# A change to a kernel

A Trainium2 kernel in raw Bass. Each change is traced through the code before it is run; then its result is given, and at the end why.

## The inputs

The reference program's inputs, by name, type and shape:

~~~text
x: float32 [8, 128, 512]
ctx_4096: float32 [8, 128, 512]
mask_BxSxS2_bk0: bool [8, 128, 128]
L0_xattn_position_bias: float32 [32, 128, 128]
L0_xattn_ln_weight: float32 [512]
L0_xattn_w_q: float32 [4096, 512]
L0_xattn_w_k: float32 [4096, 512]
L0_xattn_w_v: float32 [4096, 512]
L0_xattn_w_out: float32 [512, 4096]
L0_ffn_weight: float32 [512, 512]
L0_ffn_bias: float32 [512]
L0_ffn_gate_w: float32 [8, 512]
L0_ffn_in_channel_scale: float32 [8, 512]
L0_ffn_out_channel_scale: float32 [8, 512]
~~~

## The kernel

This version passes the check below. Parts that the changes do not touch are left out, as marked.

~~~python
from contextlib import ExitStack
import concourse.bass as bass
from concourse import mybir
F32 = mybir.dt.float32
F32R = mybir.dt.float32r
BF16 = mybir.dt.bfloat16
ALU = mybir.AluOpType
ACT = mybir.ActivationFunctionType
AX = mybir.AxisListType
P = 128
B = 8
D = 512
DC = D // P
NH = 32
HALF = B // 2
HT = HALF * P
VG = D // P
NG = NH // VG
NPAIR = NH // 2
NVG = NG // 2
E = 8
EPS = 1e-5
STACK = 64
# ... lines 24 to 28 left out
SLOT = {1: 0, 6: 1, 2: 2, 5: 3, 7: 4, 4: 5, 3: 6}
PART = {1: 0, 6: 1, 2: 1, 5: 2, 7: 2, 4: 3, 3: 3}
PARTS = (slice(0, 1), slice(1, 3), slice(3, 5), slice(5, 7))
# ... lines 32 to 44 left out
GROUPS = groups()
NKV = 2 * NPAIR
LAST = NPAIR - 1
SPLIT = NH - 4
UNITS = [(h, half) for h in range(SPLIT) for half in range(2)] + [(h, half) for half in range(2) for h in range(SPLIT, NH)]
# ... lines 50 to 52 left out
def schedule():
# ... lines 54 to 136 left out
    steps = [("WARM",), ("WS", 0), *[("WX", 0, part) for part in range(4)], ("WL", 1, 0), ("WL", 1, 1), ("VL", 0), ("WS", 1),
# ... lines 138 to 140 left out
    for k in range(at[QUERIES[1]] + 1):
# ... lines 142 to 145 left out
        if k == 1:
            new = {2: 6, 4: 2, 6: 5}
            old = {1: 3, 3: 4}
        for slot in range(7):
            if slot in new:
                steps += product(k, new[slot])
# ... lines 152 to 165 stand in the diff
    for p in range(SPLIT // 2):
        j = 4 * p
        n = q + p + 2
        prod = {i: product(n, i) for i in SLOT}
        m = NPAIR + p + 2
        load, sums = [], []
        if n + 1 < len(GROUPS):
            load = [("WL", m + 1, 0), ("WL", m + 1, 1)]
            sums = [("WS", m + 1), ("WX", m + 1, 0)]
        if p == 0:
            first = q + 1
            steps += slot(j, product(first, 7) + prod[1], product(first, 3), [], [("WX", m, 2)])
            steps += slot(j + 1, prod[6] + product(first, 4), prod[2], [("WO", p)], [("WX", m, 3)])
        else:
            o = p - 1
            steps += slot(j, outs(o, 3, 4), prod[1], outs(o, 5), [("WX", m, 1)])
            steps += slot(j + 1, outs(o, 6) + prod[6], outs(o, 7), prod[2] + [("WO", p)], [("WX", m, 2), ("WX", m, 3)])
        steps += slot(j + 2, prod[5] + prod[7], prod[3], [], [("WOL", p + 1), *load])
        steps += slot(j + 3, prod[4] + outs(p, 0), outs(p, 1), outs(p, 2), [("KV", p + 2), *sums])
# ... lines 185 to 204 stand in the diff
    group_at = {group: n for n, group in enumerate(GROUPS)}
    def count(*kinds):
        found = [step for step in steps if step[0] in kinds]
        assert len(set(found)) == len(found)
        return {step: n + 1 for n, step in enumerate(found)}
    nth_product = {step[1:]: n for step, n in count("P").items()}
    assert len(nth_product) == 7 * len(GROUPS)
    nth_act_read = count("E1", "C11")
    nth_dve_read = count("E6", "E65", "C22", "C12", "C21")
    nth_out = {step[1:]: n for step, n in count("OUT").items()}
# ... lines 215 to 218 left out
    for kind in ("S", "EXP", "N", "T", "PV", "BM"):
        assert [step[1] for step in count(kind)] == list(range(len(UNITS)))
    unit_at = {unit: j for j, unit in enumerate(UNITS)}
    with ExitStack() as ctx:
# ... lines 223 to 226 left out
        def sem(name):
            return ctx.enter_context(nc.semaphore(name))
# ... lines 229 to 233 left out
        ring = sb("ring", [P, 3, 4, 512], F32)
# ... lines 235 to 239 left out
        stats, mean_var = sb("stats", [P, B, 6], F32), sb("mean_var", [P, B, 2], F32)
        var_eps, std, rstd = sb("var_eps", [P, B], F32), sb("std", [P, B], F32), sb("rstd", [P, B], F32)
        ms, ms_eps = sb("ms", [P, B], F32), sb("ms_eps", [P, B], F32)
        rms, rrms = sb("rms", [P, B], F32), sb("rrms", [P, B], F32)
        res_scale, res_shift = sb("res_scale", [P, B], F32), sb("res_shift", [P, B], F32)
        logit_neg_max = sb("logit_neg_max", [P, B], F32)
        exps_sum, exps_inv = sb("exps_sum", [P, B], F32), sb("exps_inv", [P, B], F32)
        with ExitStack() as first:
# ... lines 248 to 251 left out
            early = sb("early", [P, 8, 512], F32, first)
        x_hi, x_lo = sb("x_hi", [P, 7, 2, 512], F32R), sb("x_lo", [P, 7, 2, 512], F32R)
# ... lines 254 to 256 left out
        o_hi, o_lo = sb("o_hi", [P, 2, B * P], F32R), sb("o_lo", [P, 2, B * P], F32R)
# ... lines 258 to 262 left out
        gate_sb, exps = sb("gate_sb", [P, DC, E], F32), sb("exps", [P, B, E], F32)
        gap = sb("gap", [P, 12 * 256 - 3 * D - B * STACK - DC * E - B * E], F32)
        bias_mask = sb("bias_mask", [P, 2, HALF, P], F32)
        acc = sb("acc", [P, B, D], F32)
        k_tiles, v_tiles = [k_first, k_second], [v_first, v_second]
        c_raw = early[:].rearrange("p (b c) t -> p b c t", c=2)
        c_sums = big_stage[:, 4:6]
        x_tiles, hs_tile, h_tiles, lnw_bc = early[:, 0:4], early[:, 4], early[:, 5:7], early[:, 7]
        mask_words = early[:, 6, 0:B * P // 4].bitcast(mybir.dt.uint32)
        mask_u8 = early[:, 6, 0:B * P // 4].bitcast(mybir.dt.uint8).rearrange("p (b k) -> p b k", k=P)
        scaled_hi = x_hi[:, 0:4].rearrange("p b c t -> p b (c t)")
        scaled_lo = x_lo[:, 0:4].rearrange("p b c t -> p b (c t)")
        sign_w = x_hi[:, 4:6].rearrange("p b c t -> p (b c) t")
        routing_t = x_hi[0:STACK, 6, 0].rearrange("p (a t) -> p a t", a=2)
        scales_split = x_lo[0:STACK, 4]
        ffn_raw = w_stage[:].rearrange("p (c h) t -> p c (h t)", h=2)
# ... lines 279 to 286 stand in the diff
        s_bank = [bank("s0"), bank("s1")]
        t_bank, o_bank = bank("t"), bank("o")
        x_bank = [t_bank, o_bank]
        d_w, d_big, d_ctx = [sem("d_w0"), sem("d_w1")], sem("d_big"), [sem(f"d_ctx{n}") for n in range(4)]
        d_save = [sem(f"d_save{n}") for n in range(3)]
        d_x, d_lnw, d_mask = [sem(f"d_x{n}") for n in range(4)], sem("d_lnw"), sem("d_mask")
        d_acc = sem("d_acc")
        d_k, d_v = [sem("d_k0"), sem("d_k1")], [sem("d_v0"), sem("d_v1")]
        d_bias, d_wo = [sem("d_bias0"), sem("d_bias1")], sem("d_wo")
        d_ffn_w, d_ffn_small, d_out = sem("d_ffn_w"), sem("d_ffn_small"), sem("d_out")
        pe_warm, pe_prod, pe_x, pe_s, pe_t = [sem(n) for n in ("pe_warm", "pe_prod", "pe_x", "pe_s", "pe_t")]
        pe_pv, pe_out, pe_nt, pe_gate, pe_rt = [sem(n) for n in ("pe_pv", "pe_out", "pe_nt", "pe_gate", "pe_rt")]
        pe_scale, pe_ffn, pe_os = sem("pe_scale"), sem("pe_ffn"), sem("pe_os")
        a_read, a_whi, a_vhi, a_chi, a_xhi = sem("a_read"), sem("a_whi"), sem("a_vhi"), sem("a_chi"), sem("a_xhi")
# ... lines 301 to 319 stand in the diff
            if p == SPLIT // 2 + 1:
                return x_lo[:, 5], x_lo[:, 6]
            return wo_hi[:], wo_lo[:]
        def ffn_bank(i):
            return proj_bank[i % 2] if i < HALF else s_bank[i % 2]
        def gate_bank(p):
            return proj_bank[p] if p < 2 else t_bank
        def in_scale_bank(p, k):
            return proj_bank[k] if p == 0 else (o_bank, s_bank[1])[k]
        def walk(parts):
            for step in steps:
                if step[0] in parts:
                    parts[step[0]](*step[1:])
        def banks_of(n):
            if n >= NKV + 2:
# ... lines 335 to 340 left out
        def weights_of(n):
            kind, *index = GROUPS[n]
# ... lines 343 to 345 left out
        def low_done(m, part):
            if m < ON_POOL:
                return v_wlo, nth_split[m, part]
            return g_wlo, nth_split[m, part] - 4 * ON_POOL
        def own_tail(m, part):
            return part == 3 and m < NPAIR and m % 2 == 1
        def split_tiles(m, part):
            if own_tail(m, part):
                return tail_hi[:], tail_lo[:]
# ... lines 355 to 360 stand in the diff
            return max(unit_at[2 * p + k, half] for k in range(2) for half in range(2)) + 1
        CTX_SOURCE = {1: c_raw[:, 0], 2: c_raw[:, 1], 3: c_raw[:, 3], 7: c_sums[:, 0], 5: c_sums[:, 1], 6: c_raw[:, 2],
                      4: c_sums[:, 0]}
        X_SOURCE = {1: big_stage[:, 0], 2: big_stage[:, 1], 3: big_stage[:, 3], 7: big_stage[:, 5], 5: big_stage[:, 4],
                    6: big_stage[:, 2], 4: big_stage[:, 5]}
# ... lines 366 to 468 left out
        def _(pool):
# ... lines 470 to 473 left out
            def pair_sums(m):
                for row in range(2):
                    pool.wait_ge(d_w[row], 16 * (m + 1))
                pool.tensor_tensor(w_stage[:, 4], w_stage[:, 0], w_stage[:, 5], ALU.subtract).then_inc(g_wsum, 1)
                pool.wait_ge(g_wsum, 4 * m + 1)
                pool.tensor_tensor(w_stage[:, 1], w_stage[:, 6], w_stage[:, 4], ALU.subtract).then_inc(g_wsum, 1)
                pool.tensor_tensor(w_stage[:, 3], w_stage[:, 5], w_stage[:, 6], ALU.add).then_inc(g_wsum, 1)
                pool.wait_ge(g_wsum, 4 * m + 2)
                pool.tensor_tensor(w_stage[:, 7], w_stage[:, 2], w_stage[:, 1], ALU.subtract).then_inc(g_wsum, 1)
            def query_weights_low(m, part):
                if m < ON_POOL:
                    return
                hi, lo = split_tiles(m, part)
                pool.wait_ge(a_whi, nth_split[m, part])
                pool.tensor_tensor(lo, w_stage[:, STAGED[part]], hi.bitcast(F32), ALU.subtract).then_inc(g_wlo, 1)
            def bias_and_mask(j):
                half, i = UNITS[j][1], bias_of(j)
                pool.wait_ge(d_bias[i % 2], 16 * (i // 2 + 1))
                if j < 2:
                    pool.wait_ge(v_mask, 2)
                    pool.wait_ge(pe_prod, last_of(group_with(NPAIR - 1)))
                else:
                    pool.wait_ge(v_score, j - 1)
                pool.tensor_tensor(bias_mask[:, j % 2], bias_raw[:, i % 2][:, None, :].to_broadcast([P, HALF, P]),
                                   mask_neg[:, halves[half], :], ALU.add).then_inc(g_bm, 1)
            def output_weights_low(p):
                hi, lo = output_tiles(p)
                pool.wait_ge(a_wo_hi, p + 1)
                pool.tensor_tensor(lo, wo_raw[:], hi.bitcast(F32), ALU.subtract).then_inc(g_wo_lo, 1)
            def clear():
                pool.wait_ge(pe_prod, max(last_of(n) for n in range(NKV)))
                pool.memset(scales_raw[:], 0.0).then_inc(g_clear, 1)
                pool.memset(routing[:], 0.0).then_inc(g_clear, 1)
# ... lines 507 to 514 stand in the diff
                pool.wait_ge(v_prod, i + 1)
# ... lines 516 to 522 stand in the diff
                act.wait_ge(pe_prod, nth_product[n, 1])
                if n >= 3 and n - 3 < NKV:
                    act.wait_ge(d_save[n % 3], 64 * (n // 3))
                elif n >= 3:
                    act.wait_ge(pe_s, last_score(n - 3 - NKV))
                act.activation(ring[:, n % 3, 0], banks_of(n)[0][:], ACT.Copy).then_inc(a_read, 1)
            def c11(n):
                act.wait_ge(pe_prod, nth_product[n, 2])
                act.activation(ring[:, n % 3, RESULT["C11"]], banks_of(n)[0][:], ACT.Copy).then_inc(a_read, 1)
            def weights_high(m, part):
                hi, _ = split_tiles(m, part)
                if part == 0:
                    act.wait_ge(d_w[0], 16 * (m + 1))
                else:
                    act.wait_ge(g_wsum, 4 * m + {1: 2, 2: 3, 3: 4}[part])
                before = m - 2 if part == 3 and m < NPAIR else m - 1
                if part == 3 and m == NPAIR:
                    before = m - 2
                if before >= 0:
                    for i in SLOT:
                        if PART[i] == part:
                            act.wait_ge(pe_prod, nth_product[group_with(before), i])
                act.activation(hi, w_stage[:, STAGED[part]], ACT.Copy).then_inc(a_whi, 1)
            def values_high(g, i):
# ... lines 547 to 552 left out
                if g:
                    act.wait_ge(pe_prod, nth_product[group_at["V", g - 1, HALF - 1], i])
                act.activation(v_hi[:, SLOT[i]], V_SOURCE[i], ACT.Copy).then_inc(a_vhi, 1)
            def ctx_high(i):
# ... lines 557 to 559 left out
                    act.wait_ge(v_csum, {7: 1, 5: 2, 6: 3, 4: 4}[i])
                act.activation(c_hi[:, SLOT[i]], CTX_SOURCE[i], ACT.Copy).then_inc(a_chi, 1)
            def root(to, frm, half, ready):
                act.wait_ge(ready, half + 1)
                act.activation(to[:, halves[half]], frm[:, halves[half]], ACT.Sqrt).then_inc(a_sqrt, 1)
            def layer_roots(half):
# ... lines 566 to 573 stand in the diff
                    act.wait_ge(v_vlo, 7 * NVG)
                half, t = divmod(i, HALF)
                act.activation(big_stage[:, 2 * half:2 * half + 2, :, t * P:(t + 1) * P].rearrange("p b c t -> p (b c) t"),
                               x_bank[i % 2][:].rearrange("p (c t) -> p c t", c=DC), ACT.Copy).then_inc(a_xt, 1)
            def x_high(i):
                if i in (1, 2, 3):
                    act.wait_ge(a_xt, B)
                else:
                    act.wait_ge(v_xsum, {7: 1, 5: 2, 6: 3, 4: 4}[i])
                act.wait_ge(pe_prod, nth_product[group_at["V", NVG - 1, HALF - 1], i])
                act.activation(x_hi[:, SLOT[i]], X_SOURCE[i], ACT.Copy).then_inc(a_xhi, 1)
            def exponentials(j):
                act.wait_ge(v_max, j + 1)
                for b in range(HALF):
                    col = j % 2 * HALF + b
                    last = act.activation(probs[:, j % 2, b, :], probs[:, j % 2, b, :], ACT.Exp,
                                          bias=neg_max[:, col:col + 1], accum_out=row_sum[:, col:col + 1])
                last.then_inc(a_exp, 1)
            def transposed(j):
                act.wait_ge(pe_t, j + 1)
                if j >= 2:
                    act.wait_ge(pe_pv, j - 1)
                act.activation(probs_t[:, j % 2, :], t_bank[:], ACT.Copy).then_inc(a_pt, 1)
# ... lines 597 to 605 stand in the diff
                    act.wait_ge(pe_prod, 7 * len(GROUPS))
# ... lines 607 to 615 stand in the diff
                act.wait_ge(v_rmax, p + 1)
                for i in (2 * p, 2 * p + 1):
                    last = act.activation(exps[:, i, :], gate_bank(p)[:, i % 2 * E:i % 2 * E + E], ACT.Exp,
                                          bias=logit_neg_max[:, i:i + 1], accum_out=exps_sum[:, i:i + 1])
                last.then_inc(a_rexp, 1)
            def routing_transposed(p):
                act.wait_ge(pe_rt, p + 1)
                if p >= 2:
                    act.wait_ge(pe_scale, 2 * (p - 1))
                    act.wait_ge(pe_os, 2 * (p - 1))
# ... lines 626 to 631 stand in the diff
                                   ACT.Copy).then_inc(a_yhi, 1)
            def out_scale(i):
                act.wait_ge(pe_os, i + 1)
                if i >= 4:
                    act.wait_ge(v_prod, i - 3)
# ... lines 637 to 643 stand in the diff
            chain = [0]
            def link(instruction):
                chain[0] += 1
                instruction.then_inc(v_chain, 1)
                dve.wait_ge(v_chain, chain[0])
            def e6(n):
                dve.wait_ge(pe_prod, nth_product[n, 6])
                dve.wait_ge(*read_done("E1", n))
                dve.tensor_tensor(ring[:, n % 3, 2], banks_of(n)[1][:], ring[:, n % 3, 0], ALU.add).then_inc(v_read, 1)
            def e65(n):
                dve.wait_ge(pe_prod, nth_product[n, 5])
                dve.tensor_tensor(ring[:, n % 3, 3], banks_of(n)[1][:], ring[:, n % 3, 0], ALU.add).then_inc(v_read, 1)
            def c22(n):
                dve.wait_ge(pe_prod, nth_product[n, 7])
                dve.wait_ge(*read_done("E65", n))
                dve.tensor_tensor(ring[:, n % 3, 3], banks_of(n)[0][:], ring[:, n % 3, 3], ALU.add).then_inc(v_read, 1)
            def c12(n):
                dve.wait_ge(pe_prod, nth_product[n, 3])
                dve.tensor_tensor(ring[:, n % 3, 0], banks_of(n)[1][:], ring[:, n % 3, 0], ALU.add).then_inc(v_read, 1)
            def c21(n):
                dve.wait_ge(pe_prod, nth_product[n, 4])
                dve.wait_ge(*read_done("E6", n))
                dve.tensor_tensor(ring[:, n % 3, 2], banks_of(n)[0][:], ring[:, n % 3, 2], ALU.add).then_inc(v_read, 1)
            def key_weights_low(m, part):
                if m >= ON_POOL:
                    return
                hi, lo = split_tiles(m, part)
                dve.wait_ge(a_whi, nth_split[m, part])
                dve.tensor_tensor(lo, w_stage[:, STAGED[part]], hi.bitcast(F32), ALU.subtract).then_inc(v_wlo, 1)
            def values_low(g, i):
                dve.wait_ge(a_vhi, nth_value_split[g, i])
                dve.tensor_tensor(v_lo[:, SLOT[i]], V_SOURCE[i], v_hi[:, SLOT[i]].bitcast(F32), ALU.subtract).then_inc(v_vlo, 1)
# ... lines 676 to 720 left out
            def variances(half, ready):
                for i in range(B)[halves[half]]:
                    last = dve.bn_aggr(mean_var[:, i, :], stats[:, i, :])
                link(last)
                dve.tensor_scalar(var_eps[:, halves[half]], mean_var[:, halves[half], 1], EPS, None, ALU.add).then_inc(ready, 1)
            def input_statistics(half):
                for i in range(B)[halves[half]]:
                    dve.wait_ge(d_x[i % HALF], 16 * (half + 1))
                    last = dve.bn_stats(stats[:, i, :], x_tiles[:, i % HALF, :])
                link(last)
                variances(half, v_var)
            def mean_squares(half):
                tiles = halves[half]
# ... lines 734 to 738 left out
            def rms_reciprocals(half):
                dve.wait_ge(a_sqrt, ROOTS["rms", half])
                tiles = halves[half]
# ... lines 742 to 747 left out
            def normed(i):
# ... lines 749 to 757 left out
                dve.scalar_tensor_tensor(out=h_tiles[:, i % 2, :], in0=hs_tile, scalar=rrms[:, i:i + 1],
                                         in1=lnw_bc, op0=ALU.mult, op1=ALU.mult).then_inc(v_h, 1)
            def x_low(i):
                dve.wait_ge(a_xhi, nth_x_split[i])
                dve.tensor_tensor(x_lo[:, SLOT[i]], X_SOURCE[i], x_hi[:, SLOT[i]].bitcast(F32), ALU.subtract).then_inc(v_xlo, 1)
            def residual(i):
                dve.wait_ge(d_acc, 16 * (i // HALF + 1))
                dve.wait_ge(v_res, 4)
                dve.tensor_scalar(acc[:, i, :], acc[:, i, :], res_scale[:, i:i + 1], res_shift[:, i:i + 1],
                                  ALU.mult, ALU.add).then_inc(v_start, 1)
            def masks():
                dve.wait_ge(d_mask, 16)
                dve.tensor_scalar(mask_neg[:], mask_u8, -1.0, MASKED, ALU.add, ALU.mult).then_inc(v_mask, 1)
                dve.tensor_reduce(row_valid[:], mask_u8, axis=AX.X, op=ALU.max).then_inc(v_mask, 1)
            def scores(j):
                dve.wait_ge(pe_s, j + 1)
# ... lines 774 to 779 left out
                dve.tensor_tensor(probs[:, j % 2], s_bank[j % 2][:].rearrange("p (b k) -> p b k", b=HALF),
                                  bias_mask[:, j % 2], ALU.add).then_inc(v_score, 1)
                dve.wait_ge(v_score, j + 1)
                dve.tensor_reduce(neg_max[:, halves[j % 2]], probs[:, j % 2], axis=AX.X, op=ALU.max, negate=True).then_inc(v_max, 1)
            def normalise(j):
                cols = halves[j % 2]
                dve.wait_ge(a_exp, j + 1)
                link(dve.reciprocal(inv_sum[:, cols], row_sum[:, cols]))
                link(dve.tensor_tensor(inv_sum[:, cols], inv_sum[:, cols], row_valid[:, halves[UNITS[j][1]]], ALU.mult))
                dve.tensor_tensor(probs[:, j % 2], probs[:, j % 2], inv_sum[:, cols, None].to_broadcast([P, HALF, P]),
                                  ALU.mult).then_inc(v_probs, 1)
# ... lines 791 to 799 stand in the diff
                if p:
                    dve.wait_ge(v_acc, nth_out[p - 1, b])
# ... lines 802 to 832 stand in the diff
                low = slice(32, 32 + E)
                dve.tensor_tensor(scales_split[low], scales_raw[low], scales_split[low].bitcast(F32),
                                  ALU.subtract).then_inc(v_scales, 1)
            def logit_maxima(p):
                pair = slice(2 * p, 2 * p + 2)
                dve.wait_ge(pe_gate, p + 1)
                dve.tensor_reduce(logit_neg_max[:, pair], gate_bank(p)[:, 0:2 * E].rearrange("p (t e) -> p t e", t=2), axis=AX.X,
                                  op=ALU.max, negate=True).then_inc(v_rmax, 1)
            def route(p):
                pair = slice(2 * p, 2 * p + 2)
                dve.wait_ge(a_rexp, p + 1)
                if p == 0:
                    dve.wait_ge(g_clear, 2)
                link(dve.reciprocal(exps_inv[:, pair], exps_sum[:, pair]))
                for i in (2 * p, 2 * p + 1):
                    high = routing[:, i, :].rearrange("p (a r) -> p a r", a=2)[:, :, 0:E]
                    last = dve.tensor_scalar(high.bitcast(F32R), exps[:, i, None, :].to_broadcast([P, 2, E]), exps_inv[:, i:i + 1],
                                             None, ALU.mult)
                link(last)
                for i in (2 * p, 2 * p + 1):
                    last = dve.scalar_tensor_tensor(out=routing[:, i, E:2 * E], in0=exps[:, i, :], scalar=exps_inv[:, i:i + 1],
                                                    in1=routing[:, i, 0:E], op0=ALU.mult, op1=ALU.subtract)
                last.then_inc(v_routing, 1)
            def scale_tiles(p):
                pair = slice(2 * p % 4, 2 * p % 4 + 2)
                for k in range(2):
                    dve.wait_ge(pe_scale, 2 * p + k + 1)
# ... lines 860 to 866 stand in the diff
                                      ALU.mult).then_inc(v_y, 1)
# ... lines 868 to 873 stand in the diff
                                      scaled_hi[:, chunks, toks].bitcast(F32), ALU.subtract).then_inc(v_ylo, 1)
            def scale_product(i):
                dve.wait_ge(pe_ffn, i + 1)
                dve.wait_ge(a_os, i + 1)
                if i >= 2:
                    dve.wait_ge(g_res, i - 1)
                dve.tensor_tensor(res_tiles[:, i % 2, :], proj_bank[i % 2][:], out_scale_tiles[:, i % 4, :],
                                  ALU.mult).then_inc(v_prod, 1)
                if i == B - 1:
                    dve.wait_ge(v_prod, B)
                    dve.wait_ge(g_xb, B)
                    dve.tensor_tensor(acc[:, i, :], acc[:, i, :], res_tiles[:, i % 2, :], ALU.add).then_inc(v_last_res, 1)
            walk({"E6": e6, "E65": e65, "C22": c22, "C12": c12, "C21": c21, "WX": key_weights_low, "VX": values_low,
# ... lines 887 to 893 stand in the diff
            freed = {}
            def take(bank_tensor):
                if bank_tensor.name in freed:
                    pe.wait_ge(*freed[bank_tensor.name])
                return bank_tensor
            def read_by(bank_tensor, semaphore, value):
                freed[bank_tensor.name] = (semaphore, value)
            def both(pair, *index):
                return pair[0][index], pair[1][index]
            everything = slice(None)
            def three(to, pairs, done, first=True):
                for n, ((left_hi, left_lo), (right_hi, right_lo)) in enumerate(pairs):
                    pe.matmul(to[:], left_hi, right_hi, start=first and n == 0, stop=False, skip_group_check=True)
                    pe.matmul(to[:], left_lo, right_hi, start=False, stop=False, skip_group_check=True)
                    last = pe.matmul(to[:], left_hi, right_lo, start=False, stop=n == len(pairs) - 1, skip_group_check=True)
                last.then_inc(done, 1)
            def product(n, i):
# ... lines 911 to 915 left out
                if kind == "V":
                    if index[1] == 0:
                        pe.wait_ge(v_vlo, nth_value_split[index[0], i])
                    toks = slice(index[1] * P, (index[1] + 1) * P)
                    pairs = [(both(acts, everything, SLOT[i], c, toks), both((v_hi, v_lo), everything, SLOT[i], c)) for c in range(2)]
                else:
# ... lines 922 to 924 left out
                    slot = SLOT[i] - PARTS[PART[i]].start
# ... lines 926 to 929 left out
            def warm_up():
                pe.wait_ge(g_ident, 1)
                for _ in range(WARM_UP):
                    last = pe.transpose(s_bank[0][:, 0:P], ident[:], ident[:])
                last.then_inc(pe_warm, 1)
                pe.wait_ge(pe_warm, 1)
            def transpose_tile(to, tile, done):
                for c in range(DC):
                    last = pe.transpose(to[:, c * P:(c + 1) * P], tile[:, c * P:(c + 1) * P], ident[:])
# ... lines 939 to 943 left out
            def score(j):
# ... lines 945 to 951 left out
                for b in range(HALF):
                    keys = k_tiles[p % 2][:, i, half * HT + b * P:half * HT + (b + 1) * P]
                    last = pe.matmul(to[:, b * P:(b + 1) * P], queries[:, b * P:(b + 1) * P], keys, start=True, stop=True)
                last.then_inc(pe_s, 1)
                read_by(to, v_score, j + 1)
            def transpose_probs(j):
                pe.wait_ge(v_probs, j + 1)
                to = take(t_bank)
                for b in range(HALF):
                    last = pe.transpose(to[:, b * P:(b + 1) * P], probs[:, j % 2, b, :], ident[:])
                last.then_inc(pe_t, 1)
                read_by(to, a_pt, j + 1)
            def probs_times_values(j):
                h, half = UNITS[j]
# ... lines 966 to 968 left out
                to = take(o_bank)
                for b in range(HALF):
                    last = pe.matmul(to[:, b * P:(b + 1) * P], v_tiles[p % 2][:, half * HALF + b, i * P:(i + 1) * P],
                                     probs_t[:, j % 2, b * P:(b + 1) * P], start=True, stop=True)
                last.then_inc(pe_pv, 1)
# ... lines 974 to 989 stand in the diff
                if p == 0:
                    pe.wait_ge(d_ffn_small, 80)
                to = take(gate_bank(p))
                for i in (2 * p, 2 * p + 1):
                    pe.wait_ge(a_nt, i + 1)
                    for c in range(DC):
                        last = pe.matmul(to[:, i % 2 * E:i % 2 * E + E], nt_tiles[:, i % 4, c * P:(c + 1) * P], gate_sb[:, c, :],
                                         start=c == 0, stop=c == DC - 1)
                last.then_inc(pe_gate, 1)
                read_by(to, a_rexp, p + 1)
            def transpose_routing(p):
                pe.wait_ge(v_routing, p + 1)
                to = take(s_bank[0])
                for i in (2 * p, 2 * p + 1):
                    last = pe.transpose(to[0:STACK, i % 2 * P:(i % 2 + 1) * P], routing[:, i, :], ident[:])
                last.then_inc(pe_rt, 1)
                read_by(to, a_rt, p + 1)
            def routed_scales(p):
# ... lines 1008 to 1010 left out
                for k in range(2):
                    to = take(in_scale_bank(p, k))
                    for c in (2 * k, 2 * k + 1):
                        last = pe.matmul(to[:, c % 2 * 2 * P:(c % 2 + 1) * 2 * P], scales_split[:, 0, c * P:(c + 1) * P],
                                         routing_t[:, p % 2, :], start=True, stop=True)
                    last.then_inc(pe_scale, 1)
                    read_by(to, v_y, 2 * p + k + 1)
            def routed_out_scale(i):
                to = take(out_bank[1])
                pe.matmul(to[:], routing_t[:, i // 2 % 2, i % 2 * P:(i % 2 + 1) * P], scales_split[:, 1, :], start=True,
                          stop=True).then_inc(pe_os, 1)
# ... lines 1022 to 1033 stand in the diff
                read_by(to, v_prod, i + 1)
            walk({"WARM": warm_up, "P": product, "X": transpose_x, "S": score, "T": transpose_probs,
                  "PV": probs_times_values, "OUT": output, "TX": ffn_transpose, "G": router, "RT": transpose_routing,
                  "R": routed_scales, "OS": routed_out_scale, "M": ffn_product})
def kernel(**inputs):
    import numpy as np
# ... lines 1040 to 1042 left out
    per_head = lambda w: w.reshape(NH, P, DC, P).transpose(0, 3, 2, 1)
    laid = {
        "x": a["x"],
        "ctx_t": a["ctx_4096"].reshape(2, HT, DC, P).transpose(0, 3, 2, 1),
# ... lines 1047 to 1066 left out
~~~

## The check

Each version is built for the chip and then run in the instruction-level simulator with its race detector on. The run must end, and the outputs must be finite and agree with the reference within bounds. A version can fail by a data race, a semaphore race, a deadlock, NaN or inf, wrong values, a read of memory that it has not written, or a refusal by the build. The simulator fills memory that was never written with NaN and refuses most reads of bytes that still belong to an earlier tile.

## Change 1, to the kernel above

~~~diff
--- before.py
+++ after.py
@@ -152,14 +152,19 @@
             if slot in old:
                 steps += product(k - 1, old[slot])
             steps += beside.get((k, slot), [])
-    def slot(j, early, middle, late, extra=()):
-        nxt = [("S", j + 1), ("EXP", j + 1)] if j + 1 < len(UNITS) else []
+    def slot(j, early, middle, late, extra=(), copy_first=False):
+        nxt = [("S", j + 1)] if j + 1 < len(UNITS) else []
+        exps = [("EXP", j + 1)] if j + 1 < len(UNITS) else []
         norm = [("N", j + 1)] if j + 1 < len(UNITS) else []
         bias = [("BM", j + 2)] if j + 2 < len(UNITS) else []
         load = []
         if 1 <= bias_of(j + 2) < len(BIASES) - 2 and bias_of(j + 2) != bias_of(j + 3):
             load = [("BL", bias_of(j + 2) + 2)]
-        return [*nxt, *early, *bias, *load, ("T", j), *middle, *norm, *extra, ("PV", j), *late]
+        if copy_first:
+            return [*nxt, *early, ("T", j), *exps, *bias, *load, *middle, *norm, *extra, ("PV", j), *late]
+        return [*nxt, *exps, *early, *bias, *load, ("T", j), *middle, *norm, *extra, ("PV", j), *late]
+    def swift(j, early, middle, late):
+        return slot(j, early, middle, late, copy_first=True)
     def outs(p, *which):
         return [("OUT", p, b) for b in which]
     q = at[QUERIES[0]]
@@ -185,20 +190,20 @@
     j = 2 * SPLIT
     a, b, c = SPLIT // 2 - 1, SPLIT // 2, SPLIT // 2 + 1
     steps += [("FW",)]
-    steps += slot(j, outs(a, 3), outs(a, 4), [], [("WO", b), ("SIGN", 0), ("WOL", c)])
-    steps += slot(j + 1, [], outs(a, 5), [], [("SIGN", 1), ("WO", c)])
-    steps += slot(j + 2, outs(b, 0), outs(b, 1, 2, 3), [], [("SIGN", 2)])
-    steps += slot(j + 3, outs(a, 6), outs(a, 7), [], [("SIGN", 3), ("SCALES",)])
-    steps += slot(j + 4, [], outs(c, 0, 1), [], [])
-    steps += slot(j + 5, outs(c, 2), outs(c, 3), [], [("ST", 0), ("ST", 1)])
-    steps += slot(j + 6, outs(b, 4, 5) + [("ST", 2), ("ST", 3), ("LN2", 0)], outs(b, 6, 7), [("NT", 2), ("NT", 3)], [("NT", 0), ("NT", 1)])
-    steps += slot(j + 7, [("TX", 0), ("TX", 1)], [("TX", 2), ("TX", 3)], [("G", 0), ("G", 1)])
-    steps += [*outs(c, 4), ("ST", 4), ("ROUTE", 0), *outs(c, 5), ("RT", 0), ("RTC", 0), ("ST", 5), ("ROUTE", 1), *outs(c, 6), ("ST", 6),
-              ("R", 0), ("RT", 1), ("RTC", 1), *outs(c, 7), ("ST", 7), ("LN2", 1), ("Y", 0), ("R", 1), ("YL", 0), ("OS", 0), ("OS", 1),
-              ("NT", 4), ("NT", 5), ("M", 0), ("TX", 4), ("TX", 5), ("Y", 1), ("NT", 6), ("NT", 7), ("M", 1), ("G", 2), ("YL", 1),
-              ("TX", 6), ("TX", 7), ("ROUTE", 2), ("OS", 2), ("M", 2), ("G", 3), ("RT", 2), ("RTC", 2), ("ROUTE", 3), ("OS", 3), ("R", 2),
-              ("M", 3), ("RT", 3), ("RTC", 3), ("Y", 2), ("YL", 2), ("OS", 4), ("R", 3), ("OS", 5), ("M", 4), ("Y", 3), ("YL", 3), ("M", 5),
-              ("OS", 6), ("M", 6), ("OS", 7), ("M", 7)]
+    steps += swift(j, outs(a, 3), outs(a, 4), [("WO", b), ("WOL", c), ("SIGN", 0)])
+    steps += swift(j + 1, outs(a, 5), outs(a, 6), [("SIGN", 1), ("SCALES",)])
+    steps += swift(j + 2, outs(a, 7), outs(b, 0), [("WO", c), ("SIGN", 2)])
+    steps += swift(j + 3, [], outs(b, 1), [*outs(b, 2), ("SIGN", 3)])
+    steps += swift(j + 4, outs(c, 0), outs(c, 1), [*outs(c, 2), ("ST", 0), ("ST", 1), *outs(c, 3)])
+    steps += swift(j + 5, [], [("ST", 2), ("ST", 3), ("LN2", 0), *outs(b, 3)], [("NT", 0), ("NT", 1)])
+    steps += swift(j + 6, [], [("TX", 0), ("TX", 1)], [("NT", 2), ("NT", 3), *outs(b, 4), *outs(b, 5)])
+    steps += swift(j + 7, [], [("TX", 2), ("TX", 3), ("G", 0)], [*outs(b, 6)])
+    steps += [("ROUTE", 0), *outs(b, 7), ("G", 1), *outs(c, 4), ("RT", 0), ("RTC", 0), ("ST", 4), ("ROUTE", 1), *outs(c, 5), ("ST", 5),
+              ("R", 0), ("RT", 1), ("RTC", 1), *outs(c, 6), ("Y", 0), ("YL", 0), ("ST", 6), ("R", 1), *outs(c, 7), ("Y", 1), ("YL", 1),
+              ("ST", 7), ("LN2", 1), ("OS", 0), ("OS", 1), ("NT", 4), ("NT", 5), ("M", 0), ("TX", 4), ("TX", 5), ("NT", 6), ("NT", 7),
+              ("G", 2), ("M", 1), ("TX", 6), ("TX", 7), ("ROUTE", 2), ("G", 3), ("OS", 2), ("RT", 2), ("RTC", 2), ("ROUTE", 3), ("M", 2),
+              ("R", 2), ("RT", 3), ("RTC", 3), ("Y", 2), ("YL", 2), ("OS", 3), ("M", 3), ("R", 3), ("OS", 4), ("Y", 3), ("YL", 3), ("M", 4),
+              ("OS", 5), ("M", 5), ("OS", 6), ("M", 6), ("OS", 7), ("M", 7)]
     return steps
 def xattn_ffn(nc, x, ctx_t, mask, pos_bias, ln_w, wq, wk, wv, wo, ffn_w, ffn_bias, gate_t, scales, out):
     steps = schedule()
@@ -279,8 +284,7 @@
         nt_tiles = ffn_raw
         y_tiles = [wo_raw[:, k] for k in range(2)]
         res_tiles = k_first[:, 0].rearrange("p (r n) -> p r n", r=2)
-        ffn_neg = ring[:, (NKV + LAST - 2) % 3]
-        n_tiles = ffn_neg
+        n_tiles = ring[:, (NKV + LAST - 2) % 3]
         out_scale_tiles = v_first[:].rearrange("p (i r) n -> p i (r n)", r=2)
         proj_bank = [bank("proj0"), bank("proj1")]
         out_bank = [bank("out0"), bank("out1")]
@@ -301,19 +305,26 @@
         a_xt, a_sqrt, a_exp, a_pt, a_ohi = sem("a_xt"), sem("a_sqrt"), sem("a_exp"), sem("a_pt"), sem("a_ohi")
         a_wo_hi = sem("a_wo_hi")
         a_nt, a_rexp, a_rt, a_os, a_yhi = sem("a_nt"), sem("a_rexp"), sem("a_rt"), sem("a_os"), sem("a_yhi")
+        a_sign, a_n = sem("a_sign"), sem("a_n")
         v_read, v_wlo, v_vlo, v_clo, v_xlo = sem("v_read"), sem("v_wlo"), sem("v_vlo"), sem("v_clo"), sem("v_xlo")
         v_csum, v_score, v_max, v_probs = sem("v_csum"), sem("v_score"), sem("v_max"), sem("v_probs")
         v_olo, v_acc, v_mask, v_hs, v_h = sem("v_olo"), sem("v_acc"), sem("v_mask"), sem("v_hs"), sem("v_h")
-        v_chain, v_var, v_ms, v_sign = sem("v_chain"), sem("v_var"), sem("v_ms"), sem("v_sign")
-        v_fvar, v_n, v_rmax, v_routing = sem("v_fvar"), sem("v_n"), sem("v_rmax"), sem("v_routing")
+        v_chain, v_var, v_ms = sem("v_chain"), sem("v_var"), sem("v_ms")
+        v_rstd, v_rmax, v_routing = sem("v_rstd"), sem("v_rmax"), sem("v_routing")
         v_y, v_ylo, v_prod, v_stats = sem("v_y"), sem("v_ylo"), sem("v_prod"), sem("v_stats")
         v_scales, v_last_res = sem("v_scales"), sem("v_last_res")
         v_vsum, v_vs4, v_xsum, v_res, v_start = sem("v_vsum"), sem("v_vs4"), sem("v_xsum"), sem("v_res"), sem("v_start")
         g_zero, g_ident, g_bm, g_wsum, g_wlo = sem("g_zero"), sem("g_ident"), sem("g_bm"), sem("g_wsum"), sem("g_wlo")
-        g_wo_lo, g_xb, g_res, g_clear = sem("g_wo_lo"), sem("g_xb"), sem("g_res"), sem("g_clear")
+        g_wo_lo, g_xb, g_res, g_clear, g_ylo = sem("g_wo_lo"), sem("g_xb"), sem("g_res"), sem("g_clear"), sem("g_ylo")
         ON_POOL = NPAIR + 3
         halves = [slice(0, HALF), slice(HALF, B)]
-        ROOTS = {("ln", 0): 1, ("rms", 0): 2, ("ln", 1): 3, ("rms", 1): 4, ("ffn", 0): 5, ("ffn", 1): 6}
+        ROOTS = {("ln", 0): 1, ("rms", 0): 2, ("ln", 1): 3, ("rms", 1): 4}
+        def attention_tiles(p, half):
+            if p == SPLIT // 2 + 1 and half == 0:
+                return x_hi[:, 0:2, 1], x_lo[:, 0:2, 1]
+            if p == SPLIT // 2 and half == 1:
+                return x_hi[:, 2:4, 1], x_lo[:, 2:4, 1]
+            return o_hi[:, :, half * HT:(half + 1) * HT], o_lo[:, :, half * HT:(half + 1) * HT]
         def output_tiles(p):
             if p == SPLIT // 2:
                 return [tiles[:, 0:4].rearrange("p (k a) t -> p k (a t)", a=2) for tiles in (w_hi, w_lo)]
@@ -355,6 +366,12 @@
             return w_hi[:, PARTS[part]], w_lo[:, PARTS[part]]
         def ctx_low_done(i):
             return v_clo, nth_ctx_split[i]
+        nth_scaled_low_pool = {pk: n + 1 for n, pk in enumerate([(0, 0), (0, 1), (1, 0), (1, 1), (2, 1), (3, 1)])}
+        nth_scaled_low = {(2, 0): 1, (3, 0): 2}
+        def scaled_low_done(p, k):
+            if (p, k) in nth_scaled_low_pool:
+                return g_ylo, nth_scaled_low_pool[p, k]
+            return v_ylo, nth_scaled_low[p, k]
         def last_of(n):
             return max(nth_product[n, i] for i in SLOT)
         def last_score(p):
@@ -507,8 +524,16 @@
             def ffn_bias_on(i):
                 if i == 0:
                     pool.wait_ge(d_ffn_small, 80)
-                pool.wait_ge(v_n, i + 1)
+                pool.wait_ge(a_n, i + 1)
                 pool.tensor_tensor(acc[:, i, :], acc[:, i, :], ffn_bias_bc[:], ALU.add).then_inc(g_xb, 1)
+            def scaled_low(p):
+                toks = slice(2 * p * P, 2 * (p + 1) * P)
+                for k in range(2):
+                    if (p, k) in nth_scaled_low_pool:
+                        chunks = slice(2 * k, 2 * k + 2)
+                        pool.wait_ge(a_yhi, 2 * p + k + 1)
+                        pool.tensor_tensor(scaled_lo[:, chunks, toks], y_tiles[k].rearrange("p (c t) -> p c t", c=2),
+                                           scaled_hi[:, chunks, toks].bitcast(F32), ALU.subtract).then_inc(g_ylo, 1)
             def last_sum(i):
                 if i == B - 1:
                     return
@@ -516,7 +541,7 @@
                 pool.wait_ge(g_xb, i + 1)
                 pool.tensor_tensor(acc[:, i, :], acc[:, i, :], res_tiles[:, i % 2, :], ALU.add).then_inc(g_res, 1)
             walk({"WS": pair_sums, "WX": query_weights_low, "BM": bias_and_mask, "WO": output_weights_low, "SMALL": clear,
-                  "NT": ffn_bias_on, "M": last_sum})
+                  "NT": ffn_bias_on, "YL": scaled_low, "M": last_sum})
         @block.scalar
         def _(act):
             def first_read(n):
@@ -566,8 +591,6 @@
                 root(std, var_eps, half, v_var)
             def rms_roots(half):
                 root(rms, ms_eps, half, v_ms)
-            def ffn_root(half):
-                root(std, var_eps, half, v_fvar)
             def x_transposed(i):
                 act.wait_ge(pe_x, i + 1)
                 if i == 0:
@@ -597,9 +620,12 @@
             def out_high(j):
                 h, half = UNITS[j]
                 act.wait_ge(pe_pv, j + 1)
-                if h >= 2:
-                    act.wait_ge(pe_out, max(nth_out[h // 2 - 1, half * HALF + b] for b in range(HALF)))
-                act.activation(o_hi[:, h % 2, half * HT:(half + 1) * HT], o_bank[:], ACT.Copy).then_inc(a_ohi, 1)
+                before = {(SPLIT // 2 + 1, 1): SPLIT // 2 - 1}.get((h // 2, half), h // 2 - 1)
+                if (h // 2, half) in ((SPLIT // 2 + 1, 0), (SPLIT // 2, 1)):
+                    act.wait_ge(pe_prod, 7 * len(GROUPS))
+                elif h >= 2:
+                    act.wait_ge(pe_out, max(nth_out[before, half * HALF + b] for b in range(HALF)))
+                act.activation(attention_tiles(h // 2, half)[0][:, h % 2], o_bank[:], ACT.Copy).then_inc(a_ohi, 1)
             def output_weights_high(p):
                 act.wait_ge(d_wo, 16 * (p + 1))
                 if p >= SPLIT // 2:
@@ -607,9 +633,24 @@
                 elif p:
                     act.wait_ge(pe_out, max(nth_out[p - 1, b] for b in range(B)))
                 act.activation(output_tiles(p)[0], wo_raw[:], ACT.Copy).then_inc(a_wo_hi, 1)
+            def signs(c):
+                if c == 0:
+                    act.wait_ge(d_ffn_w, 16)
+                    act.wait_ge(pe_prod, 7 * len(GROUPS))
+                act.activation(sign_w[:, c, :], ffn_raw[:, c, :], ACT.Sign).then_inc(a_sign, 1)
+            def normal_tile(i):
+                act.wait_ge(v_rstd, i // HALF + 1)
+                if i == 0:
+                    act.wait_ge(pe_s, last_score(LAST - 2))
+                elif i >= HALF:
+                    act.wait_ge(pe_nt, i - 3)
+                act.activation(n_tiles[:, i % 4, :], acc[:, i, :], ACT.Identity, bias=res_shift[:, i:i + 1],
+                               scale=rstd[:, i:i + 1]).then_inc(a_n, 1)
             def ffn_transposed(i):
                 act.wait_ge(pe_nt, i + 1)
-                if i >= 4:
+                if i == 0:
+                    act.wait_ge(a_sign, DC)
+                elif i >= 4:
                     act.wait_ge(v_y, 2 * (i // 2 - 1))
                 act.activation(nt_tiles[:, i % 4, :], ffn_bank(i)[:], ACT.Copy).then_inc(a_nt, 1)
             def router_exponentials(p):
@@ -626,6 +667,9 @@
                 act.activation(routing_t[:, p % 2, :], s_bank[0][0:STACK, 0:2 * P], ACT.Copy).then_inc(a_rt, 1)
             def scaled_high(p):
                 toks = slice(2 * p * P, 2 * (p + 1) * P)
+                if p == 2:
+                    act.wait_ge(pe_out, max(nth_out[SPLIT // 2, HALF + b] for b in range(HALF)))
+                    act.wait_ge(pe_out, max(nth_out[SPLIT // 2 + 1, b] for b in range(HALF)))
                 for k in range(2):
                     act.wait_ge(v_y, 2 * p + k + 1)
                     act.activation(scaled_hi[:, 2 * k:2 * k + 2, toks], y_tiles[k].rearrange("p (c t) -> p c t", c=2),
@@ -637,7 +681,7 @@
                 act.activation(out_scale_tiles[:, i % 4, :], out_bank[1][:], ACT.Copy).then_inc(a_os, 1)
             walk({"E1": first_read, "C11": c11, "WX": weights_high, "VX": values_high, "CX": ctx_high, "LN": layer_roots,
                   "RMS": rms_roots, "X": x_transposed, "XX": x_high, "EXP": exponentials, "T": transposed, "PV": out_high,
-                  "WO": output_weights_high, "LN2": ffn_root, "TX": ffn_transposed, "G": router_exponentials,
+                  "WO": output_weights_high, "SIGN": signs, "NT": normal_tile, "TX": ffn_transposed, "G": router_exponentials,
                   "RTC": routing_transposed, "YL": scaled_high, "OS": out_scale})
         @block.vector
         def _(dve):
@@ -791,9 +835,8 @@
             def out_low(j):
                 h, half = UNITS[j]
                 dve.wait_ge(a_ohi, j + 1)
-                part = slice(half * HT, (half + 1) * HT)
-                dve.tensor_tensor(o_lo[:, h % 2, part], o_bank[:], o_hi[:, h % 2, part].bitcast(F32),
-                                  ALU.subtract).then_inc(v_olo, 1)
+                hi, lo = attention_tiles(h // 2, half)
+                dve.tensor_tensor(lo[:, h % 2], o_bank[:], hi[:, h % 2].bitcast(F32), ALU.subtract).then_inc(v_olo, 1)
             def add_out(p, b):
                 n = nth_out[p, b]
                 dve.wait_ge(pe_out, n)
@@ -802,31 +845,23 @@
                 else:
                     dve.wait_ge(v_start, B)
                 dve.tensor_tensor(acc[:, b, :], out_bank[n % 2][:], acc[:, b, :], ALU.add).then_inc(v_acc, 1)
-            def signs(c):
-                if c == 0:
-                    dve.wait_ge(d_ffn_w, 16)
-                    dve.wait_ge(pe_prod, 7 * len(GROUPS))
-                    dve.wait_ge(pe_s, last_score(LAST - 2))
-                link(dve.tensor_scalar(ffn_neg[:, c, :], ffn_raw[:, c, :], 0.0, None, ALU.is_lt))
-                dve.scalar_tensor_tensor(out=sign_w[:, c, :], in0=ffn_raw[:, c, :], scalar=0.0, in1=ffn_neg[:, c, :],
-                                         op0=ALU.is_gt, op1=ALU.subtract).then_inc(v_sign, 1)
             def ffn_statistics(b):
                 dve.wait_ge(v_acc, nth_out[LAST, b])
                 dve.bn_stats(stats[:, b, :], acc[:, b, :]).then_inc(v_stats, 1)
             def ffn_norms(half):
-                dve.wait_ge(v_stats, (half + 1) * HALF)
-                variances(half, v_fvar)
-            def normal_tile(i):
-                if i % HALF == 0:
-                    tiles = halves[i // HALF]
-                    dve.wait_ge(a_sqrt, ROOTS["ffn", i // HALF])
-                    link(dve.reciprocal(rstd[:, tiles], std[:, tiles]))
-                if i < 4:
-                    dve.wait_ge(v_sign, DC)
-                else:
-                    dve.wait_ge(pe_nt, i - 3)
-                dve.tensor_scalar(n_tiles[:, i % 4, :], acc[:, i, :], mean_var[:, i, 0:1], rstd[:, i:i + 1],
-                                  ALU.subtract, ALU.mult).then_inc(v_n, 1)
+                tiles = halves[half]
+                for i in range(B)[tiles]:
+                    last = dve.bn_aggr(mean_var[:, i, :], stats[:, i, :])
+                link(last)
+                link(dve.tensor_scalar(var_eps[:, tiles], mean_var[:, tiles, 1], EPS, None, ALU.add))
+                link(dve.tensor_scalar(std[:, tiles], var_eps[:, tiles], -0.5, None, ALU.mult))
+                link(dve.tensor_tensor(ms[:, tiles], std[:, tiles], std[:, tiles], ALU.mult))
+                link(dve.scalar_tensor_tensor(out=ms[:, tiles], in0=var_eps[:, tiles], scalar=-0.5, in1=ms[:, tiles],
+                                              op0=ALU.mult, op1=ALU.mult))
+                link(dve.scalar_tensor_tensor(out=rstd[:, tiles], in0=ms[:, tiles], scalar=1.5, in1=std[:, tiles],
+                                              op0=ALU.add, op1=ALU.mult))
+                dve.scalar_tensor_tensor(out=res_shift[:, tiles], in0=mean_var[:, tiles, 0], scalar=-1.0, in1=rstd[:, tiles],
+                                         op0=ALU.mult, op1=ALU.mult).then_inc(v_rstd, 1)
             def split_scales():
                 dve.wait_ge(d_ffn_small, 80)
                 link(dve.tensor_copy(scales_split, scales_raw[:]))
@@ -860,7 +895,7 @@
                     if p == 0:
                         dve.wait_ge(g_wo_lo, NPAIR)
                     else:
-                        dve.wait_ge(v_ylo, 2 * p - 1 + k)
+                        dve.wait_ge(*scaled_low_done(p - 1, k))
                     nt_pair = nt_tiles[:, pair, :].rearrange("p r (c t) -> p c r t", c=DC)[:, 2 * k:2 * k + 2]
                     dve.tensor_tensor(y_tiles[k].rearrange("p (c r t) -> p c r t", c=2, r=2),
                                       in_scale_bank(p, k)[:].rearrange("p (c r t) -> p c r t", c=2, r=2), nt_pair,
@@ -868,6 +903,8 @@
             def scaled_low(p):
                 toks = slice(2 * p * P, 2 * (p + 1) * P)
                 for k in range(2):
+                    if (p, k) in nth_scaled_low_pool:
+                        continue
                     chunks = slice(2 * k, 2 * k + 2)
                     dve.wait_ge(a_yhi, 2 * p + k + 1)
                     dve.tensor_tensor(scaled_lo[:, chunks, toks], y_tiles[k].rearrange("p (c t) -> p c t", c=2),
@@ -887,7 +924,7 @@
                   "VS": value_sums, "VS4": value_last_sum,
                   "CT": ctx_sum, "CX": ctx_low, "LN": input_statistics, "RMS": mean_squares, "RMSR": rms_reciprocals, "H": normed,
                   "XT": x_sum, "XX": x_low, "RES": residual, "MASK": masks, "S": scores, "N": normalise,
-                  "PV": out_low, "OUT": add_out, "SIGN": signs, "ST": ffn_statistics, "LN2": ffn_norms, "NT": normal_tile,
+                  "PV": out_low, "OUT": add_out, "ST": ffn_statistics, "LN2": ffn_norms,
                   "SCALES": split_scales, "G": logit_maxima, "ROUTE": route, "Y": scale_tiles, "YL": scaled_low, "M": scale_product})
         @block.tensor
         def _(pe):
@@ -974,16 +1011,16 @@
                 read_by(to, v_olo, j + 1)
             def output(p, b):
                 n = nth_out[p, b]
-                tiles = output_tiles(p)
+                tiles, attended = output_tiles(p), attention_tiles(p, b // HALF)
+                toks = slice(b % HALF * P, (b % HALF + 1) * P)
                 pe.wait_ge(g_wo_lo, p + 1)
                 pe.wait_ge(v_olo, max(unit_at[2 * p + k, b // HALF] for k in range(2)) + 1)
                 to = take(out_bank[n % 2])
-                toks = slice(b * P, (b + 1) * P)
-                three(to, [(both((o_hi, o_lo), everything, k, toks), both(tiles, everything, k, everything))
+                three(to, [(both(attended, everything, k, toks), both(tiles, everything, k, everything))
                            for k in range(2)], pe_out)
                 read_by(to, v_acc, n)
             def ffn_transpose(i):
-                pe.wait_ge(v_n, i + 1)
+                pe.wait_ge(a_n, i + 1)
                 transpose_tile(take(ffn_bank(i)), n_tiles[:, i % 4, :], pe_nt)
                 read_by(ffn_bank(i), a_nt, i + 1)
             def router(p):
@@ -1022,12 +1059,12 @@
                 read_by(to, a_os, i + 1)
             def ffn_product(i):
                 if i == 0:
-                    pe.wait_ge(v_sign, DC)
+                    pe.wait_ge(a_sign, DC)
                 to = take(proj_bank[i % 2])
                 toks = slice(i * P, (i + 1) * P)
                 for c in range(DC):
                     if c % 2 == 0:
-                        pe.wait_ge(v_ylo, i // 2 * 2 + c // 2 + 1)
+                        pe.wait_ge(*scaled_low_done(i // 2, c // 2))
                     pe.matmul(to[:], scaled_hi[:, c, toks], sign_w[:, c, :], start=c == 0, stop=False)
                     last = pe.matmul(to[:], scaled_lo[:, c, toks], sign_w[:, c, :], start=False, stop=c == DC - 1)
                 last.then_inc(pe_ffn, 1)
~~~

### Trace

1. Diff inventory, in order.
- `slot` splits `("EXP", j + 1)` from `("S", j + 1)`. With `copy_first` the exponentials follow `("T", j)`; `swift` selects that.
- The tail from `j = 2 * SPLIT` is rewritten: order of OUT, ST, LN2, NT, TX, G, SCALES, SIGN, Y, YL, OS and M.
- `n_tiles` names the ring slot directly.
- Semaphores: `a_sign`, `a_n`, `g_ylo`, `v_rstd` are added; `v_sign`, `v_fvar`, `v_n` go. `ROOTS` loses its ffn entries.
- `attention_tiles` puts pair 15 half 0 and pair 14 half 1 into `x_hi`/`x_lo[:, 0:4, 1]`.
- `scaled_low_done` divides the low parts between Pool (`g_ylo`) and DVE (`v_ylo`).
- Pool: `ffn_bias_on` waits on `a_n`; new `scaled_low`.
- ACT: `ffn_root` goes; `signs`, `normal_tile` and a rewritten `out_high` come; `scaled_high` gains waits.
- DVE: `signs` and `normal_tile` go; `ffn_norms` is rewritten with a DVE root; `out_low` uses the new tiles.
- PE: `output`, `ffn_transpose` and `ffn_product` take the new tiles and semaphores.

2. Constants. `NH = 32`, so `SPLIT = 28`, `NPAIR = 16`, `LAST = 15`, and `a, b, c = 13, 14, 15`. `j = 56`. Units 56 to 59 are heads 28 to 31 of half 0; units 60 to 63 are the same heads of half 1. Pair 14 half 0 is ready after PV 57, pair 15 half 0 after PV 59, pair 14 half 1 after PV 61, and pair 15 half 1 after PV 63.

3. `slot` with `copy_first`, at j = 56. ACT walks T 56, EXP 57, PV 56. `transposed(56)` waits `pe_t` 57. PE issues S 57, outs(13,3), T 56, where T 56 waits `v_probs` 57 from N 56 in the previous slot. EXP 57 waits `v_max` 58, from DVE's S 57. N 57 on DVE comes after `middle` and waits `a_exp` 58. Does T 56 need anything from EXP 57? It needs only N 56, so no cycle arises here. At j = 63 there is no next unit and `exps` is empty.

4. Order of OUT steps by tile of `acc`. `outs(13, 0, 1, 2)` come from the loop's last trip. Then, in tail order:
- slot 56: (13,3), (13,4)
- slot 57: (13,5), (13,6)
- slot 58: (13,7), (14,0)
- slot 59: (14,1), (14,2)
- slot 60: (15,0), (15,1), (15,2), ST 0, ST 1, (15,3)
- slot 61: ST 2, ST 3, LN2 0, (14,3)
- slot 62 late: (14,4), (14,5)
- slot 63 late: (14,6)
- after that (14,7), then (15,4) to (15,7).

Tile 3 stands out: `[*outs(c, 2), ("ST", 0), ("ST", 1), *outs(c, 3)]` precedes `[("ST", 2), ("ST", 3), ("LN2", 0), *outs(b, 3)]`. Pair 15 comes before pair 14. Tiles 0, 1, 2 and 4 to 7 keep 14 before 15.

5. Does any wait depend on pair order? `add_out` has `if p: dve.wait_ge(v_acc, nth_out[p - 1, b])`. For (15,3) that is `nth_out[14, 3]`. `nth_out` comes from `count("OUT")`, which numbers steps in list order. With `nth_out[15, 3] = N`, the very next OUT is (14,3), so the wait is for N + 1. `add_out` ends in `.then_inc(v_acc, 1)`, and its OUT steps reach DVE through `walk`, in list order.

When DVE arrives at (15,3), N - 1 adds precede it, so `v_acc` is at most N - 1. The wait needs N + 1. The two missing increments are (15,3) itself and (14,3), which sits behind the wait on the same queue. The Trainium skill's PSUM page gives VectorE's queue as strict FIFO, so (14,3) cannot pass. Every printed use of `v_acc` treats it as the count of OUT adds, for instance `read_by(to, v_acc, n)`.

6. Could PE or another engine rescue it? PE can issue OUT (15,3), since `take` waits the release of two adds earlier, N - 2. It can also issue (14,3), released by add N - 1, provided its other waits are met. Neither increments `v_acc`. PE's later work needs `v_probs` from N 61 and later normalisations, which lie behind the DVE wait; `normalise(61)` is a `norm` step in slot 60, ahead of `late`, so it has run, while N 62 has not. ACT's `normal_tile(0)` waits `v_rstd` 1, also behind. Everything drains into the stuck DVE.

7. Does an earlier fault come first? `signs(0)` on ACT waits `d_ffn_w` 16 and all products, then writes `sign_w = x_hi[:, 4:6]`. `n_tiles` is no longer written by it, and the removed `pe_s` wait reappears in `normal_tile(0)`. `ACT.Sign` reads SBUF and writes F32R in SBUF, legal for ACT.

8. `split_scales` moved to slot 57 and lost the DVE wait on `pe_prod` that `signs` carried. It writes `x_lo[:, 4]`, formerly a product operand. DVE has by then waited `pe_out` for (13,3) to (13,6), matmuls issued after every product in `steps`; matmuls complete in program order by the skill's TensorE page. That ordering covers the overwrite.

9. `attention_tiles`: unit 58 writes `x_hi[:, 0, 1]`. `out_high` waits `pe_prod` of all groups first, and `out_low` follows `a_ohi`. Unit 60 writes `x_hi[:, 2, 1]` likewise. `o_hi` half 0 holding pair 14 is not overwritten by pair 15. For (15, 1) `before` is 13, the last holder of that half. These buffers hold in either order of OUT. `scaled_hi` tokens 512 and up share those bytes, and `scaled_high(2)` waits both sets of reads.

10. Later places. `ffn_norms` drops `dve.wait_ge(v_stats, (half + 1) * HALF)`, yet `bn_aggr` reads `stats` that ST 3 just wrote on DVE. The skill's VectorE page says the per-op drain does not make a same-engine read-after-write safe, and `input_statistics` uses `link(last)` there. No printed wait replaces it, so this is a second suspected fault, a data race. It lies after the blocked (15,3). Had the run got there, ST 3 would also have measured tile 3 without pair 14's sum.

11. Pool's six low parts follow YL order p = 0 to 3, with (0,0), (0,1), (1,0), (1,1), (2,1), (3,1) counted 1 to 6; DVE's (2,0) and (3,0) count 1 and 2. The counts agree with the waits.

12. Weighing. The wait in `add_out(15, 3)` asks for `v_acc` = N + 1 while only N - 1 earlier increments exist and the rest are behind it on the same queue. This holds on every schedule and precedes the missing `v_stats` wait. The forecast is a deadlock.

Verdict before the run: it deadlocks (chance of passing: 3 in 100).

### Result

The version deadlocked.

~~~text
DeadlockException: Deadlock detected!
simulate(): machine quiescent with 24 timeline(s) still parked — deadlock:
  core 0 I-10668: parked on SemWait { wait: SyncWait { sync_type: semaphore, id: 166, ant_name: Some("v_probs"), wait_mode: sem_ge_imm, wait_value: Some(63), wait_reg: None }, receive_overhead_ns: 12 }
  core 0 I-1432: parked on SemWait { wait: SyncWait { sync_type: semaphore, id: 157, ant_name: Some("a_n"), wait_mode: sem_ge_imm, wait_value: Some(1), wait_reg: None }, receive_overhead_ns: 35 }
  core 0 I-3054: parked on SemWait { wait: SyncWait { sync_type: semaphore, id: 165, ant_name: Some("v_max"), wait_mode: sem_ge_imm, wait_value: Some(63), wait_reg: None }, receive_overhead_ns: 8 }
[cut]
~~~

## Trying a fix

Steps 4 to 6 found it: `a_n` 1, `v_max` 63 and `v_probs` 63 need LN2 0, S 62 and N 62, all behind `add_out(15, 3)`; the message is cut. A repair needs (14,3) first, step 10's wait, and a root: `std` starts at -0.5 times variance.

~~~diff
--- before.py
+++ after.py
@@ -194,7 +194,7 @@
     steps += swift(j + 1, outs(a, 5), outs(a, 6), [("SIGN", 1), ("SCALES",)])
     steps += swift(j + 2, outs(a, 7), outs(b, 0), [("WO", c), ("SIGN", 2)])
-    steps += swift(j + 3, [], outs(b, 1), [*outs(b, 2), ("SIGN", 3)])
+    steps += swift(j + 3, [], outs(b, 1), [*outs(b, 2, 3), ("SIGN", 3)])
     steps += swift(j + 4, outs(c, 0), outs(c, 1), [*outs(c, 2), ("ST", 0), ("ST", 1), *outs(c, 3)])
-    steps += swift(j + 5, [], [("ST", 2), ("ST", 3), ("LN2", 0), *outs(b, 3)], [("NT", 0), ("NT", 1)])
+    steps += swift(j + 5, [], [("ST", 2), ("ST", 3), ("LN2", 0)], [("NT", 0), ("NT", 1)])
     steps += swift(j + 6, [], [("TX", 0), ("TX", 1)], [("NT", 2), ("NT", 3), *outs(b, 4), *outs(b, 5)])
     steps += swift(j + 7, [], [("TX", 2), ("TX", 3), ("G", 0)], [*outs(b, 6)])
@@ -850,4 +850,5 @@
                 dve.bn_stats(stats[:, b, :], acc[:, b, :]).then_inc(v_stats, 1)
             def ffn_norms(half):
+                dve.wait_ge(v_stats, (half + 1) * HALF)
                 tiles = halves[half]
                 for i in range(B)[tiles]:
@@ -855,5 +856,12 @@
                 link(last)
                 link(dve.tensor_scalar(var_eps[:, tiles], mean_var[:, tiles, 1], EPS, None, ALU.add))
-                link(dve.tensor_scalar(std[:, tiles], var_eps[:, tiles], -0.5, None, ALU.mult))
+                link(dve.tensor_scalar(std[:, tiles], var_eps[:, tiles], 0.5, 0.5, ALU.mult, ALU.add))
+                for _ in range(6):
+                    link(dve.reciprocal(rstd[:, tiles], std[:, tiles]))
+                    link(dve.tensor_tensor(rstd[:, tiles], var_eps[:, tiles], rstd[:, tiles], ALU.mult))
+                    link(dve.tensor_tensor(ms[:, tiles], std[:, tiles], rstd[:, tiles], ALU.add))
+                    link(dve.tensor_scalar(std[:, tiles], ms[:, tiles], 0.5, None, ALU.mult))
+                link(dve.reciprocal(rstd[:, tiles], std[:, tiles]))
+                link(dve.tensor_copy(std[:, tiles], rstd[:, tiles]))
                 link(dve.tensor_tensor(ms[:, tiles], std[:, tiles], std[:, tiles], ALU.mult))
                 link(dve.scalar_tensor_tensor(out=ms[:, tiles], in0=var_eps[:, tiles], scalar=-0.5, in1=ms[:, tiles],
~~~

Pair 14 now precedes pair 15 on every tile, so each `v_acc` wait counts earlier adds. The `v_stats` waits ask for 4 and 8 increments already queued. Six averaging steps bring `std` to the square root, its reciprocal seeds the printed refinement, and every step is linked. No allocation grows. The risks are a variance far from 1, which would need more steps, and left-out DMA waits at the moved SCALES or WO steps. Chance of passing: 77 in 100.

The patched version passed the check.

The run confirms the patch as a whole; no hunk was tested alone, and it was not run on a chip. It cures the fault: OUT (14,3) now precedes (15,3), and the root stays on DVE. It gives up the place of (14,3) behind `("LN2", 0)` and makes one linked instruction 27 for each half. Six averaging steps sufficed for the check's variances, and are not proven for others.

## Why change 1 failed

The wait in `add_out` stands in the first kernel too. There `outs(b, 1, 2, 3)` preceded `outs(c, 3)`, which kept the count within reach. The deciding rule is the code's arithmetic plus the strict FIFO order of VectorE's queue, which step 5 cites. A chip would hang as well.

The removed `v_stats` wait rests on a second rule: the drain does not make a same-engine read-after-write safe. The missing root rests on arithmetic alone.

The trace in hindsight. Step 5 decided it, and it holds. Step 6 first counts N 61 among the work behind the DVE wait, which is false, and then corrects itself: N 61 is done and N 62 is not.

Step 10's second suspected fault, the dropped `v_stats` wait, was not run alone. The patched version has the wait back.

The trace missed another fault. Step 1 calls the new `ffn_norms` a "DVE root", which is false, and no step works it out. It yields `(1.5 - 0.125 v^3) * (-0.5 v)`; at v = 1 that is -0.6875, where 1/sqrt(v) is 1. Wrong values would follow past the deadlock (not run alone). The patched version computes the root by averaging, takes its reciprocal, and keeps the printed refinement after it.

To carry over. When a schedule list is reordered and its positions become semaphore counts, check for each step that the count it waits for can be reached. Where only the waiting in-order queue raises the semaphore, as with `v_acc`, steps earlier on that queue must reach it. Also evaluate any rewritten formula at one number.
